# A change to a kernel

A Trainium2 kernel in Tile for eight cores. Each change is traced through the code before it is run; then its result is given, and at the end why.

## The inputs

From the reference program:

~~~python
kernel_name = 'mk_xattn_ffn_d1_seqx_r2_02179f'
~~~

The reference program's inputs, by name, type and shape, before any split over the cores:

~~~text
x: bfloat16 [32, 512, 512]
ctx_1024: bfloat16 [32, 512, 512]
L0_xattn_Wq: bfloat16 [512, 512]
L0_xattn_bq: bfloat16 [512]
L0_xattn_Wk: bfloat16 [512, 512]
L0_xattn_bk: bfloat16 [512]
L0_xattn_Wv: bfloat16 [512, 512]
L0_xattn_bv: bfloat16 [512]
L0_ffn_W: bfloat16 [512, 512]
L0_ffn_b: bfloat16 [512]
L0_ffn_lora_down: bfloat16 [4, 100]
L0_ffn_lora_up: bfloat16 [50, 4]
L0_ffn_down_aux: bfloat16 [100, 512]
L0_ffn_up_aux: bfloat16 [512, 50]
~~~

## The kernel

This version passes the check below.

~~~python
from concourse import mybir
from concourse.bass import MemoryType
from concourse.libnrt import PhysicalAddress, logical_to_physical_core_id
from concourse.masks import make_identity
from concourse.replica_groups import get_dma_mask_from_physical
P = 128
D = 512
T = 4
R = 8
C = D // R
NB = 4
EPS = 1e-5
BF = mybir.dt.bfloat16
F32 = mybir.dt.float32
ALU = mybir.AluOpType
ACTF = mybir.ActivationFunctionType
AX = mybir.AxisListType.X
GROUP = [list(range(8))]
def input_shard_spec():
    every = ("core_a", "core_b", "hbm")
    return {
        "x": (every, None, None),
        "ctx_1024": (every, None, None),
        "L0_xattn_Wk": (None, every),
        "L0_ffn_W": (every, None),
        "L0_ffn_up_aux": (every, None),
    }
def kernel(tc, ins, outs):
    nc = tc.nc
    x, ctx = ins["x"], ins["ctx_1024"]
    V, S, PE, G = nc.vector, nc.scalar, nc.tensor, nc.gpsimd
    outv = outs[0].rearrange("(r b) (t p) d -> b t p r d", b=NB, p=P)
    def tiled(ap):
        return ap.rearrange("(t p) d -> p t d", p=P)
    with (
        tc.sbuf_pool(name="const", bufs=1) as cst,
        tc.tile_pool(name="dr", bufs=1, space=MemoryType.DRAM) as dr,
        tc.sbuf_pool(name="work", bufs=2) as wk,
        tc.sbuf_pool(name="small", bufs=8) as sm,
        tc.psum_pool(name="mm", bufs=6) as pmm,
        tc.psum_pool(name="tp", bufs=2) as ptp,
    ):
        recv_d = dr.tile([2, 7, P, T * D], BF, name="recv_d")
        recv = cst.tile([P, 7, 2, T * D], BF, name="recv")
        xs = [cst.tile([P, T, D], BF, name=f"x{b}") for b in range(NB)]
        xb = [cst.tile([P, T, D], BF, name=f"xb{b}") for b in range(NB)]
        cs = [wk.tile([P, T, D], BF, name="cs") for b in range(NB)]
        wq = cst.tile([P, T, D], BF, name="wq")
        wks = cst.tile([P, T, C], BF, name="wks")
        wvT = cst.tile([P, T, D], BF, name="wvT")
        wvn = cst.tile([P, T, D], BF, name="wvn")
        m_sb = cst.tile([P, T, D], BF, name="m_sb")
        wfs = cst.tile([C, D], BF, name="wfs")
        wcs = cst.tile([C, D], BF, name="wcs")
        m_own = cst.tile([P, T * C + 2], BF, name="m_own")
        m_all = cst.tile([P, R, T * C + 2], BF, name="m_all")
        wf_own = cst.tile([P, T * C], BF, name="wf_own")
        wf_all = cst.tile([P, R, T * C], BF, name="wf_all")
        ident = cst.tile([P, P], BF, name="ident")
        bv_bc = cst.tile([P, D], BF, name="bv_bc")
        b_bc = cst.tile([P, D], BF, name="b_bc")
        bq_c = cst.tile([P, T], BF, name="bq_c")
        c_col = cst.tile([P, T], F32, name="c_col")
        ldT = cst.tile([100, 4], BF, name="ldT")
        lup = cst.tile([50, 4], BF, name="lup")
        dax = cst.tile([100, D], BF, name="dax")
        uas = cst.tile([C, 50], BF, name="uas")
        uasT = cst.tile([50, C], BF, name="uasT")
        t1 = cst.tile([4, D], BF, name="t1")
        wsum = cst.tile([C, 1], F32, name="wsum")
        t1sum = cst.tile([4, 1], F32, name="t1sum")
        t2 = cst.tile([4, C], BF, name="t2")
        eps_c = cst.tile([P, 1], F32, name="eps_c")
        cold = cst.tile([P, D], BF, name="cold")
        junk = cst.tile([P, D], BF, name="junk")
        S.preload_act_table_set("natural_log_exp_and_others")
        V.memset(cold[:], 0.0)
        with nc.allow_non_contiguous_dma(reason="small"):
            nc.sync.dma_start(cs[0][:], tiled(ctx[0]))
            nc.sync.dma_start(wvn[:], tiled(ins["L0_xattn_Wv"]))
            nc.sync.dma_start(wks[:], tiled(ins["L0_xattn_Wk"]))
            nc.sync.dma_start(wq[:], tiled(ins["L0_xattn_Wq"]))
            nc.sync.dma_start(bq_c[:], ins["L0_xattn_bq"].rearrange("(t p) -> p t", p=P))
            nc.sync.dma_start(xs[0][:], tiled(x[0]))
            nc.sync.dma_start(ldT[:], ins["L0_ffn_lora_down"].rearrange("r d -> d r"))
        nc.sync.dma_start(lup[:], ins["L0_ffn_lora_up"][:])
        nc.sync.dma_start(uas[:], ins["L0_ffn_up_aux"][:])
        nc.sync.dma_start(dax[:], ins["L0_ffn_down_aux"][:])
        nc.sync.dma_start(wfs[:], ins["L0_ffn_W"][:])
        nc.sync.dma_start(bv_bc[:], ins["L0_xattn_bv"][:].partition_broadcast(P))
        nc.sync.dma_start(b_bc[:], ins["L0_ffn_b"][:].partition_broadcast(P))
        nc.sync.dma_start(cs[1][:], tiled(ctx[1]))
        nc.sync.dma_start(xs[1][:], tiled(x[1]))
        for b in range(2, NB):
            nc.sync.dma_start(cs[b][:], tiled(ctx[b]))
            nc.sync.dma_start(xs[b][:], tiled(x[b]))
        V.memset(eps_c[:], EPS)
        make_identity(nc, ident[:])
        def land(b, s):
            return recv_d[b, s] if b < 2 else recv[:, s, b - 2, :]
        def prep_m():
            ps = pmm.tile([P, D], F32, name="mm")
            for dt in range(T):
                for e in range(T):
                    PE.matmul(ps[:, dt * C:(dt + 1) * C], wq[:, e, dt * P:(dt + 1) * P], wks[:, e, :], start=e == 0, stop=e == T - 1)
            S.copy(m_own[:, 0:T * C], ps[:, 0:T * C])
            pc = pmm.tile([P, D], F32, name="mm")
            for h in range(2):
                for e in range(T):
                    PE.matmul(pc[h * C:(h + 1) * C, 0:1], wks[:, e, :], bq_c[:, e:e + 1], start=e == 0, stop=e == T - 1)
            hi = m_own[:, T * C:T * C + 1]
            V.tensor_copy(hi, pc[:, 0:1])
            V.tensor_sub(m_own[:, T * C + 1:], pc[:, 0:1], hi)
        def warm(n):
            ps = pmm.tile([P, D], F32, name="mm")
            for _ in range(n):
                PE.matmul(ps[:], cold[:, 0:P], cold[:], start=True, stop=True)
        def f_center_in():
            S.activation(junk[0:C, :], wfs[:], ACTF.Copy, accum_out=wsum[:])
        def f_t1_pe():
            tp = ptp.tile([P, 2, T, P], BF, name="tp")
            PE.transpose(tp[0:50, 0, 0, 0:C], uas[:], ident[0:C, 0:C])
            ps = pmm.tile([P, D], F32, name="mm")
            PE.matmul(ps[0:4, :], ldT[:], dax[:], start=True, stop=True)
            return tp, ps
        def f_t1_act(tp, ps):
            S.copy(uasT[:], tp[0:50, 0, 0, 0:C])
            S.activation(t1[:], ps[0:4, :], ACTF.Copy, accum_out=t1sum[:])
        def f_t2():
            ps = pmm.tile([P, D], F32, name="mm")
            PE.matmul(ps[0:4, 0:C], lup[:], uasT[:], start=True, stop=True)
            S.copy(t2[:], ps[0:4, 0:C])
        def f_t1c():
            V.tensor_scalar(t1sum[:], t1sum[:], 1.0 / D, None, ALU.mult)
            V.tensor_scalar(t1[:], t1[:], t1sum[:], None, ALU.subtract)
            V.tensor_scalar(wsum[:], wsum[:], -1.0 / D, None, ALU.mult)
        def f_w():
            ps = pmm.tile([P, D], F32, name="mm")
            PE.matmul(ps[0:C, :], t2[:], t1[:], start=True, stop=True)
            V.scalar_tensor_tensor(wcs[:], ps[0:C, :], wsum[:], wfs[:], ALU.add, ALU.add)
        def f_wt():
            tp = ptp.tile([P, 2, T, P], BF, name="tp")
            for k in range(T):
                PE.transpose(tp[:, 0, k, 0:C], wcs[:, k * P:(k + 1) * P], ident[0:C, 0:C])
            S.copy(wf_own[:].rearrange("p (k c) -> p k c", k=T), tp[:, 0, :, 0:C])
        def gather(every, own):
            with tc.collective(replica_groups=GROUP, shared_outs=[every[:]], sems=1) as cc:
                cc.remote_dma_broadcast_einops(every[:], own[:], remote_sem=cc.sems[0], repeat="R p f -> S p R f")
                cc.wait_inc(cc.sems[0], 16, acquire=[every[:]])
        def unpack_m():
            for h in range(2):
                half = slice(h * C, (h + 1) * C)
                G.tensor_add(c_col[half, :], m_all[half, h::2, T * C], m_all[half, h::2, T * C + 1])
            for e in range(T):
                G.tensor_copy(
                    m_sb[:, e, :].rearrange("p (k r c) -> p k r c", k=T, r=2),
                    m_all[:, 2 * e:2 * e + 2, 0:T * C].rearrange("p r (k c) -> p k r c", k=T),
                )
        def add_bv(b):
            for t in range(T):
                G.tensor_add(xb[b][:, t, :], xs[b][:, t, :], bv_bc[:])
        def transpose_pair(dst, src, t0, eng, wide=False):
            if wide:
                tp = pmm.tile([P, D], F32, name="mm")[:].bitcast(BF).rearrange("p (j k n) -> p j k n", j=2, k=T)
            else:
                tp = ptp.tile([P, 2, T, P], BF, name="tp")[:]
            for j in range(2):
                for k in range(T):
                    PE.transpose(tp[:, j, k, :], src[:, t0 + j, k * P:(k + 1) * P], ident[:])
            o = dst[:, :, t0 * P:(t0 + 2) * P].rearrange("p k (j n) -> p j k n", j=2)
            if eng is V:
                V.tensor_copy(o, tp)
            else:
                S.copy(o, tp)
        def transpose_tile(dst, src, t):
            tp = ptp.tile([P, T, P], BF, name="tp")
            for k in range(T):
                PE.transpose(tp[:, k, :], src[:, t, k * P:(k + 1) * P], ident[:])
            S.copy(dst[:, :, t * P:(t + 1) * P], tp[:])
        def u_stat(b, t):
            if t == 0:
                st_b[b]["mv"] = sm.tile([P, T, 2], F32, name="mva")
            st = sm.tile([P, 6], F32, name="sta")
            V.bn_stats(st[:], xs[b][:, t, :])
            V.bn_aggr(st_b[b]["mv"][:, t, :], st[:])
        def u_stat_act_sum(b, t):
            mv = st_b[b]["mv"]
            S.activation(junk[:], xs[b][:, t, :], ACTF.Copy, accum_out=mv[:, t, 0:1])
        def u_stat_mean(b, t):
            mv = st_b[b]["mv"]
            nmean = st_b[b]["nm1"] = sm.tile([P, 1], F32, name="nm1", bufs=1)
            V.tensor_scalar(mv[:, t, 0:1], mv[:, t, 0:1], 1.0 / D, None, ALU.mult)
            V.tensor_scalar(nmean[:], mv[:, t, 0:1], -1.0, None, ALU.mult)
        def u_stat_act_sq(b, t):
            mv = st_b[b]["mv"]
            S.activation(junk[:], xs[b][:, t, :], ACTF.Square, bias=st_b[b]["nm1"][:], accum_out=mv[:, t, 1:2])
        def u_rstd(b, t0=0, t1=T, summed=False):
            if t0 == 0:
                st_b[b]["rstd"] = sm.tile([P, T], F32, name="rstda")
            rstd, var = st_b[b]["rstd"], st_b[b]["mv"][:, :, 1]
            if summed:
                S.activation(rstd[:, t0:t1 - 1], var[:, t0:t1 - 1], ACTF.Ln, bias=eps_c[:])
                S.activation(rstd[:, t1 - 1:t1], var[:, t1 - 1:t1], ACTF.Ln, bias=eps_c[:], scale=1.0 / D)
            else:
                S.activation(rstd[:, t0:t1], var[:, t0:t1], ACTF.Ln, bias=eps_c[:])
            S.activation(rstd[:, t0:t1], rstd[:, t0:t1], ACTF.Exp, scale=-0.5)
        def u_xn(b, t):
            if t == 0:
                st_b[b]["xn"] = wk.tile([P, T, D], BF, name="xn", bufs=1)
            d = st_b[b]
            V.tensor_scalar(d["xn"][:, t, :], xs[b][:, t, :], d["mv"][:, t, 0:1], d["rstd"][:, t:t + 1], ALU.subtract, ALU.mult)
        st_b = [dict() for _ in range(NB)]
        def u_ln(b):
            for t in range(T if b > 1 else 0):
                u_stat(b, t)
            u_rstd(b)
            for t in range(T):
                u_xn(b, t)
        def u_ct(b, t0, eng=None):
            if t0 == 0:
                st_b[b]["cT"] = wk.tile([P, T, D], BF, name="cT")
            transpose_pair(st_b[b]["cT"], cs[b], t0, eng or (S if t0 else V))
        def u_xt(b, t0, eng=None):
            if t0 == 0:
                st_b[b]["xT"] = wk.tile([P, T, D], BF, name="xT")
            transpose_pair(st_b[b]["xT"], st_b[b]["xn"], t0, eng or (S if t0 else V))
        def u_v(b, t):
            if t == 0:
                st_b[b]["v"] = wk.tile([P, T, D], BF, name="v", bufs=3)
            ps = mm4(st_b[b]["cT"], t, wvT)
            S.copy(st_b[b]["v"][:, t, :], ps[:])
        def u_q(b, e):
            if e == 0:
                st_b[b]["qT"] = wk.tile([P, T, D], BF, name="qT")
            ps = pmm.tile([P, D], F32, name="mm")
            for k in range(T):
                PE.matmul(ps[:], m_sb[:, e, k * P:(k + 1) * P], st_b[b]["xT"][:, k, :], start=k == 0, stop=k == T - 1)
            V.tensor_scalar(st_b[b]["qT"][:, e, :], ps[:], c_col[:, e:e + 1], None, ALU.add)
        def mm4(lhs, t, rhs):
            ps = pmm.tile([P, D], F32, name="mm")
            for k in range(T):
                PE.matmul(ps[:], lhs[:, k, t * P:(t + 1) * P], rhs[:, k, :], start=k == 0, stop=k == T - 1)
            return ps
        def u_s(b, t):
            d = st_b[b]
            if t == 0:
                for n in ("p", "pT", "x1", "x1T"):
                    d[n] = wk.tile([P, T, D], BF, name=n)
            ps = mm4(d["qT"], t, d["cT"])
            nm = sm.tile([P, 1], F32, name="nm")
            V.reduce_max(nm[:], ps[:], AX, negate=True)
            rs = sm.tile([P, 1], F32, name="rs")
            ri = d["ri", t] = sm.tile([P, 1], F32, name="ri")
            S.activation(d["p"][:, t, :], ps[:], ACTF.Exp, bias=nm[:], accum_out=rs[:])
            V.reciprocal(ri[:], rs[:])
        def u_pt(b, t):
            transpose_tile(st_b[b]["pT"], st_b[b]["p"], t)
        def u_av(b, t):
            d = st_b[b]
            ps = mm4(d["pT"], t, d["v"])
            x1 = d["x1"]
            sx = sm.tile([P, 1], F32, name="sx")
            V.scalar_tensor_tensor(x1[:, t, :], ps[:], d["ri", t][:], xb[b][:, t, :], ALU.mult, ALU.add, accum_out=sx[:])
            nmean = sm.tile([P, 1], F32, name="nmean")
            V.tensor_scalar(nmean[:], sx[:], -1.0 / D, None, ALU.mult)
            ss = sm.tile([P, 1], F32, name="ss")
            d["nmean", t], d["ss", t] = nmean, ss
        def u_x1t(b, t):
            d = st_b[b]
            transpose_tile(d["x1T"], d["x1"], t)
            ss = d["ss", t]
            S.activation(junk[:], d["x1"][:, t, :], ACTF.Square, bias=d["nmean", t][:], accum_out=ss[:])
            r2 = d["r2", t] = sm.tile([P, 1], F32, name="r2")
            S.activation(r2[:], ss[:], ACTF.Ln, bias=eps_c[:], scale=1.0 / D)
            S.activation(r2[:], r2[:], ACTF.Exp, scale=-0.5)
            x1b = d["x1b", t] = wk.tile([P, D], BF, name="x1b")
            V.tensor_add(x1b[:], d["x1"][:, t, :], b_bc[:])
        def u_ffn_last(b, t):
            d = st_b[b]
            for h in range(2):
                cols = slice(h * D // 2, (h + 1) * D // 2)
                ps = pmm.tile([P, D], F32, name="mm")
                for k in range(T):
                    PE.matmul(
                        ps[:, cols], d["x1T"][:, k, t * P:(t + 1) * P],
                        wf_all[:, h * R // 2:(h + 1) * R // 2, k * C:(k + 1) * C], start=k == 0, stop=k == T - 1,
                    )
                V.scalar_tensor_tensor(xb[b][:, t, cols], ps[:, cols], d["r2", t][:], d["x1b", t][:, cols], ALU.mult, ALU.add)
        def u_ffn(b, t):
            d = st_b[b]
            if b * T + t == NB * T - 1:
                return u_ffn_last(b, t)
            ps = pmm.tile([P, D], F32, name="mm")
            for k in range(T):
                PE.matmul(ps[:], d["x1T"][:, k, t * P:(t + 1) * P], wf_all[:, :, k * C:(k + 1) * C], start=k == 0, stop=k == T - 1)
            V.scalar_tensor_tensor(xb[b][:, t, :], ps[:], d["r2", t][:], d["x1b", t][:], ALU.mult, ALU.add)
        def go(f, j):
            if 0 <= j < NB * T:
                f(j // T, j % T)
        def slot(i, fill_a, fill_b):
            go(u_av, i)
            go(u_pt, i + 1)
            for f in fill_a:
                f()
            go(u_ffn, i - 1)
            go(u_s, i + 2)
            go(u_x1t, i)
            for f in fill_b:
                f()
        def front(b):
            if b >= NB:
                return [([], [])] * T
            return [
                ([lambda: u_ln(b), lambda: u_ct(b, 0)], [lambda: u_ct(b, 2), lambda: u_v(b, 0)]),
                ([lambda: u_v(b, 1), lambda: u_xt(b, 0)], [lambda: u_v(b, 2), lambda: u_xt(b, 2)]),
                ([lambda: u_v(b, 3), lambda: u_q(b, 0)], [lambda: u_q(b, 1)]),
                ([lambda: u_q(b, 2)], [lambda: u_q(b, 3)]),
            ]
        with tc.manual_schedule(engines={mybir.EngineType.PE, mybir.EngineType.DVE, mybir.EngineType.Activation, mybir.EngineType.Pool}):
            warm(7)
            u_ct(0, 0)
            u_ct(0, 2, V)
            transpose_pair(wvT, wvn, 0, V, True)
            transpose_pair(wvT, wvn, 2, V, True)
            warm(3)
            prep_m()
            gather(m_all, m_own)
            u_v(0, 0)
            u_stat(0, 0)
            u_stat_act_sum(0, 3)
            u_stat(0, 1)
            u_v(0, 1)
            tp_ps = f_t1_pe()
            u_stat_mean(0, 3)
            u_rstd(0, 0, 2)
            u_stat(0, 2)
            u_stat_act_sq(0, 3)
            u_xn(0, 0)
            u_xn(0, 1)
            u_rstd(0, 2, 4, True)
            f_t1_act(*tp_ps)
            u_xn(0, 2)
            u_xn(0, 3)
            u_v(0, 2)
            u_v(0, 3)
            u_xt(0, 0)
            f_t2()
            u_xt(0, 2, V)
            f_center_in()
            unpack_m()
            f_t1c()
            add_bv(0)
            for t in range(T):
                u_q(0, t)
                if t == 0:
                    f_w()
                if t == 1:
                    f_wt()
                    gather(wf_all, wf_own)
                u_stat(1, t)
            for b in range(1, NB):
                add_bv(b)
        fr = front(1)
        u_s(0, 0)
        for f in fr[0][0]:
            f()
        u_s(0, 1)
        for f in fr[0][1]:
            f()
        u_pt(0, 0)
        for f in fr[1][0] + fr[1][1]:
            f()
        for b in range(NB):
            nf = front(b + 2)
            for t in range(T):
                slot(b * T + t, *(fr[t + 2] if t < 2 else nf[t - 2]))
            fr = nf
        slot(NB * T, [], [])
        pieces = [(b, t, 0, D) for b in range(NB - 1) for t in range(T)]
        pieces += [(NB - 1, t, h, h + D // 2) for t in range(T) for h in (0, D // 2)]
        with tc.collective(replica_groups=GROUP, shared_outs=[recv[:], recv_d[:]], sems=len(pieces)) as cc:
            for arm in tc.SwitchCoreId([mybir.EngineType.Pool, mybir.EngineType.SP], n=128):
                lg = arm.logical
                r = lg % 8
                root = logical_to_physical_core_id(lg - r, arm.node_id_4)
                if r:
                    dst = PhysicalAddress.from_phys(root, node_id=arm.node_id_4)
                    mask = get_dma_mask_from_physical(int(arm) % 128, root)
                    mask = sum(1 << i for i in [i for i in range(16) if mask >> i & 1][:8])
                    for i, (b, t, lo, hi) in enumerate(pieces):
                        cc.remote_dma(
                            land(b, r - 1)[:, t * D + lo:t * D + hi], xb[b][:, t, lo:hi],
                            remote_sem=cc.sems[i], pid=dst.pnc, routing_id=dst.rid, dma_engine_mask=mask,
                        )
                else:
                    cc.wait_entry_barrier(synchronizes=[recv[:], recv_d[:]])
                    for i, (b, t, lo, hi) in enumerate(pieces):
                        nc.sync.dma_start(outv[b, t, :, 0, lo:hi], xb[b][:, t, lo:hi])
                        cols = slice(t * D + lo, t * D + hi)
                        got = recv_d[b][:, :, cols] if b < 2 else recv[:, :, b - 2, cols]
                        cc.wait_inc(cc.sems[i], 7 * 8, acquire=[got])
                        src = got.rearrange("s p d -> p s d") if b < 2 else got
                        nc.sync.dma_start(outv[b, t, :, 1:8, lo:hi], src)
~~~

## The check

Each version is built for the chip and then run in the instruction-level simulator with its race detector on. The run must end, and the outputs must be finite and agree with the reference within bounds. A version can fail by a data race, a semaphore race, a deadlock, NaN or inf, wrong values, a read of memory that it has not written, or a refusal by the build. The simulator fills memory that was never written with NaN and refuses most reads of bytes that still belong to an earlier tile. Tile gives a tile its slot at its first write; tiles of one tag take their slots in the order in which the code first writes them, while other ready work may be reordered; a deadlock over slots is found when the kernel is built.

## Change 1, to the kernel above

~~~diff
--- before.py
+++ after.py
@@ -78,10 +78,10 @@
         with nc.allow_non_contiguous_dma(reason="small"):
             nc.sync.dma_start(cs[0][:], tiled(ctx[0]))
             nc.sync.dma_start(wvn[:], tiled(ins["L0_xattn_Wv"]))
+            nc.sync.dma_start(xs[0][:], tiled(x[0]))
             nc.sync.dma_start(wks[:], tiled(ins["L0_xattn_Wk"]))
             nc.sync.dma_start(wq[:], tiled(ins["L0_xattn_Wq"]))
             nc.sync.dma_start(bq_c[:], ins["L0_xattn_bq"].rearrange("(t p) -> p t", p=P))
-            nc.sync.dma_start(xs[0][:], tiled(x[0]))
             nc.sync.dma_start(ldT[:], ins["L0_ffn_lora_down"].rearrange("r d -> d r"))
         nc.sync.dma_start(lup[:], ins["L0_ffn_lora_up"][:])
         nc.sync.dma_start(uas[:], ins["L0_ffn_up_aux"][:])
@@ -89,11 +89,6 @@
         nc.sync.dma_start(wfs[:], ins["L0_ffn_W"][:])
         nc.sync.dma_start(bv_bc[:], ins["L0_xattn_bv"][:].partition_broadcast(P))
         nc.sync.dma_start(b_bc[:], ins["L0_ffn_b"][:].partition_broadcast(P))
-        nc.sync.dma_start(cs[1][:], tiled(ctx[1]))
-        nc.sync.dma_start(xs[1][:], tiled(x[1]))
-        for b in range(2, NB):
-            nc.sync.dma_start(cs[b][:], tiled(ctx[b]))
-            nc.sync.dma_start(xs[b][:], tiled(x[b]))
         V.memset(eps_c[:], EPS)
         make_identity(nc, ident[:])
         def land(b, s):
@@ -150,9 +145,9 @@
         def unpack_m():
             for h in range(2):
                 half = slice(h * C, (h + 1) * C)
-                G.tensor_add(c_col[half, :], m_all[half, h::2, T * C], m_all[half, h::2, T * C + 1])
+                V.tensor_add(c_col[half, :], m_all[half, h::2, T * C], m_all[half, h::2, T * C + 1])
             for e in range(T):
-                G.tensor_copy(
+                V.tensor_copy(
                     m_sb[:, e, :].rearrange("p (k r c) -> p k r c", k=T, r=2),
                     m_all[:, 2 * e:2 * e + 2, 0:T * C].rearrange("p r (k c) -> p k r c", k=T),
                 )
@@ -319,33 +314,38 @@
         with tc.manual_schedule(engines={mybir.EngineType.PE, mybir.EngineType.DVE, mybir.EngineType.Activation, mybir.EngineType.Pool}):
             warm(7)
             u_ct(0, 0)
-            u_ct(0, 2, V)
+            u_ct(0, 2)
             transpose_pair(wvT, wvn, 0, V, True)
             transpose_pair(wvT, wvn, 2, V, True)
             warm(3)
-            prep_m()
-            gather(m_all, m_own)
             u_v(0, 0)
             u_stat(0, 0)
             u_stat_act_sum(0, 3)
             u_stat(0, 1)
             u_v(0, 1)
-            tp_ps = f_t1_pe()
             u_stat_mean(0, 3)
             u_rstd(0, 0, 2)
             u_stat(0, 2)
             u_stat_act_sq(0, 3)
+            prep_m()
+            gather(m_all, m_own)
+            nc.scalar.dma_start(cs[1][:], tiled(ctx[1]))
             u_xn(0, 0)
             u_xn(0, 1)
             u_rstd(0, 2, 4, True)
-            f_t1_act(*tp_ps)
+            nc.scalar.dma_start(xs[1][:], tiled(x[1]))
+            for b in range(2, NB):
+                nc.sync.dma_start(cs[b][:], tiled(ctx[b]))
+                nc.sync.dma_start(xs[b][:], tiled(x[b]))
+            u_v(0, 2)
             u_xn(0, 2)
             u_xn(0, 3)
-            u_v(0, 2)
+            u_xt(0, 0, V)
             u_v(0, 3)
-            u_xt(0, 0)
+            tp_ps = f_t1_pe()
+            u_xt(0, 2, V)
+            f_t1_act(*tp_ps)
             f_t2()
-            u_xt(0, 2, V)
             f_center_in()
             unpack_m()
             f_t1c()
@@ -376,8 +376,9 @@
                 slot(b * T + t, *(fr[t + 2] if t < 2 else nf[t - 2]))
             fr = nf
         slot(NB * T, [], [])
-        pieces = [(b, t, 0, D) for b in range(NB - 1) for t in range(T)]
-        pieces += [(NB - 1, t, h, h + D // 2) for t in range(T) for h in (0, D // 2)]
+        pieces = [(b, t, 2, 0, D) for b in range(NB - 1) for t in (0, 2)]
+        pieces[-1:] = [(NB - 2, t, 1, 0, D) for t in (2, 3)]
+        pieces += [(NB - 1, t, 1, h, h + D // 2) for t in range(T) for h in (0, D // 2)]
         with tc.collective(replica_groups=GROUP, shared_outs=[recv[:], recv_d[:]], sems=len(pieces)) as cc:
             for arm in tc.SwitchCoreId([mybir.EngineType.Pool, mybir.EngineType.SP], n=128):
                 lg = arm.logical
@@ -387,17 +388,20 @@
                     dst = PhysicalAddress.from_phys(root, node_id=arm.node_id_4)
                     mask = get_dma_mask_from_physical(int(arm) % 128, root)
                     mask = sum(1 << i for i in [i for i in range(16) if mask >> i & 1][:8])
-                    for i, (b, t, lo, hi) in enumerate(pieces):
+                    for i, (b, t, n, lo, hi) in enumerate(pieces):
                         cc.remote_dma(
-                            land(b, r - 1)[:, t * D + lo:t * D + hi], xb[b][:, t, lo:hi],
+                            land(b, r - 1)[:, t * D + lo:(t + n - 1) * D + hi], xb[b][:, t:t + n, lo:hi].rearrange("p t d -> p (t d)") if n > 1 else xb[b][:, t, lo:hi],
                             remote_sem=cc.sems[i], pid=dst.pnc, routing_id=dst.rid, dma_engine_mask=mask,
                         )
                 else:
                     cc.wait_entry_barrier(synchronizes=[recv[:], recv_d[:]])
-                    for i, (b, t, lo, hi) in enumerate(pieces):
-                        nc.sync.dma_start(outv[b, t, :, 0, lo:hi], xb[b][:, t, lo:hi])
-                        cols = slice(t * D + lo, t * D + hi)
+                    for i, (b, t, n, lo, hi) in enumerate(pieces):
+                        for j in range(t, t + n):
+                            nc.sync.dma_start(outv[b, j, :, 0, lo:hi], xb[b][:, j, lo:hi])
+                        cols = slice(t * D + lo, (t + n - 1) * D + hi)
                         got = recv_d[b][:, :, cols] if b < 2 else recv[:, :, b - 2, cols]
                         cc.wait_inc(cc.sems[i], 7 * 8, acquire=[got])
-                        src = got.rearrange("s p d -> p s d") if b < 2 else got
-                        nc.sync.dma_start(outv[b, t, :, 1:8, lo:hi], src)
+                        for j in range(n):
+                            part = got[:, :, j * D:j * D + hi - lo]
+                            src = part.rearrange("s p d -> p s d") if b < 2 else part
+                            nc.sync.dma_start(outv[b, t + j, :, 1:8, lo:hi], src)
~~~

### Trace

1. The diff, hunk by hunk.
 - Load list: `xs[0]` moves ahead of `wks`; the loads of `cs[1]`, `xs[1]`, `cs[2..3]`, `xs[2..3]` leave this place. Tag `cs` has two slots in pool `work`.
 - `unpack_m`: `c_col` and `m_sb` are produced by `V` instead of `G`.
 - Opening sequence: `u_ct(0, 2)` copies on `S`; `prep_m` and the first gather come after two `u_v` calls and the statistics; `cs[1]` and `xs[1]` load from the ACT queue, the rest from SP; `f_t1_pe`/`f_t1_act` move later; `u_xt(0, 0)` copies on `V`. Tags `mm` (6), `tp` (2).
 - `pieces` becomes a five-field list with `n` tiles per piece; `sems=len(pieces)` changes.
 - Sender and receiver index `recv`, `recv_d`, `xb` and `outv` by `t`, `n`, `lo`, `hi`.

2. Load list. `xs[0]` is first read by `u_stat(0, 0)`, and its own load is still above it. Every tensor whose load was removed must have a new one: `cs[1]` and `xs[1]` by `nc.scalar.dma_start`, `b` in 2, 3 by the loop `for b in range(2, NB)`. First readers: `xs[1]` by `u_stat(1, t)`, which comes later; `cs[1]` by `u_ct(1, 0)` in `front(1)`, later; `xs[2]`, `xs[3]` by `add_bv(b)`, at the end of the block. All writes precede their reads in the code, so Tile sees read-after-write edges.

3. Slots of `cs`. First writes in code order: `cs[0]`, `cs[1]` (ACT), `cs[2]`, `cs[3]` (SP). `cs[0]` and `cs[1]` take the two slots. `cs[2]` needs `cs[0]` released; its readers are the transposes of `u_ct(0, 0)` and `u_ct(0, 2)`, early on PE. `cs[3]` needs `cs[1]` released, by `u_ct(1, 0)` and `u_ct(1, 2)` after the block. Can that close a cycle? `add_bv(3)` on Pool reads `xs[3]`, whose load is written after `cs[3]` on SP. Taking SP even in strict code order, the chain is `add_bv(3)` → `xs[3]` → `cs[3]` → `u_ct(1, 2)` → PE, DVE and ACT work before it. That work needs the `m_all` gather and the `wf_own` gather, both ahead of `add_bv(1)` on Pool. It also needs `add_bv(0)` only for `u_av(0, ·)`, later. Nothing before `u_ct(1, 2)` needs Pool work behind `add_bv(3)`. No cycle closes.

4. ACT as issuer. SP and ACT are both HWDGE issuers in the Trainium skill's DMA page, and these are plain copies without cast (`x` and `ctx` were already loaded from SP into the same BF tiles). `cs[1]` goes to a free slot and `xs[1]` is a constant tile, so neither load makes ACT wait for a slot. Neighbours on ACT are the `m_own` copy before and `u_rstd(0, 2, 4, True)` after; they share no bytes with the loads. Completion, not queue position, gates the readers through Tile's semaphores.

5. `unpack_m` on `V`. For h = 1, both inputs start at partition 64: `m_all[half, 1::2, 256]` and `m_all[half, 1::2, 257]`, four values each, output `c_col[64:128, 0:4]`. The Trainium skill's VectorE page warns of two SBUF inputs starting in different quadrants; here they are in the same one, so this is not an instruction of that hazard. Bytes are SBUF, BF in and F32 out. The `tensor_copy` has shapes [128, 4, 2, 64] on both sides, three free dims, legal for one operand. Is the gather's arrival ordered before DVE reads? `cc.wait_inc(cc.sems[0], 16, acquire=[every[:]])` names all of `m_all`, and the DVE read is written after it, so the dependency is on a tile access and not on Pool's queue. PE's reads of `wf_all` take the same form of edge.

6. Manual order of the opening, for a cross-engine cycle.
 - PE: warm, ct0, ct2, wvT pairs, warm, v0, v1, prep_m, v2, xt0, v3, t1, xt2, t2, then q.
 - DVE: ct0 copy, wvT copies, stat0, stat1, mean3, stat2, the `m_own` tail, xn0, xn1, xn2, xn3, xt0 copy, xt2 copy, unpack, t1c.
 - ACT: ct2 copy, v0, sum3, v1, rstd 0–2, sq3, `m_own` copy, cs1, rstd 2–4, xs1, v2, v3, t1 copies, t2, center.
 `u_stat_act_sum(0, 3)` writes `mv`, whose tile `u_stat(0, 0)` creates in the previous call. mean3 waits for sum3; rstd 0–2 waits for stat1, ahead of mean3 on DVE; sq3 waits for mean3's `nm1`; rstd 2–4 waits for stat2 and sq3; xn2 waits for rstd 2–4; xt0 on PE waits for xn0 and xn1; v3 on ACT waits for PE's v3, which is behind xt0. xn0 sits behind the `m_own` tail, which waits only for prep_m on PE. Each edge points backwards in the lists, so the order is consistent.

7. PSUM slots. `tp` order: ct0, ct2, xt0, t1, xt2, later f_wt. xt0 takes ct0's slot and t1 takes ct2's; xt2 needs xt0's copy on DVE, which stands behind xn2 and xn3 and so waits for rstd 2–4, or t1's copy on ACT, and neither waits for xt2. t1's slot is freed by `f_t1_act`, before `f_wt` asks. `mm` order: warm, two wide, warm, v0, v1, prep `ps`, prep `pc`, v2, v3, t1, t2. v2 is the ninth and takes a slot freed by then; t2 is the twelfth and takes one of the older slots. Does t1's `ps` held until `f_t1_act` matter? Only f_t2 follows it before release, with older slots free. Bank conflicts between tiles live at the same time are excluded, as these hold distinct banks.

8. Values of the moved calculations. `f_t2` reads `uasT` after `f_t1_act`; `f_t1c` reads `t1sum` and `wsum` after `f_t1_act` and `f_center_in`; `f_w` comes later. `u_xt(0, 2, V)` reads `xn` tiles 2 and 3 after `u_xn(0, 2)` and `u_xn(0, 3)`. The arithmetic is unchanged.

9. `pieces`. The first comprehension gives (0,0), (0,2), (1,0), (1,2), (2,0), (2,2), all n = 2. `pieces[-1:] = ...` replaces the last with (2,2) and (2,3), n = 1. Then eight halves for b = 3. Total 7 + 8 = 15 semaphores, every tile covered once. Is any tile lost? b = 2 has tiles 0–1, 2, 3: no.

10. Sender. First piece: destination columns 0:1·512+512 = 0:1024, source `xb[0][:, 0:2, 0:512]` merged to [128, 1024], contiguous. (1,2): 1024:2048. (2,3), n = 1: 1536:2048, source [128, 512]. Last: (3,3,1,256,512): 1792:2048, source [128, 256]. Shapes agree. The merged read covers two tiles, so both `u_ffn` writes are dependencies.

11. Receiver. Each piece is still one remote DMA per sender over an eight-engine mask on 128 partitions; seven senders give 7 · 8 = 56, matching `wait_inc(..., 7 * 8)`. Sender and receiver enumerate the same list, so index i pairs. `got` for (0,2) is `recv_d[0][:, :, 1024:2048]`; `part` for j = 0 is 0:512, for j = 1 is 512:1024, going to `outv[0, 2]` and `outv[0, 3]`. For halves `part` is 0:256, all of `got`. For b = 2 the layout is [P, 7, cols], already p, s, d. All reads lie within the acquired range, one semaphore per piece, so no other piece's increments can meet a wait. The local copies `outv[b, j, :, 0]` use t and t + 1.

12. Forecast. The riskiest new access is DVE reading `m_all`, filled by other cores; `acquire=[every[:]]` closes it. Next is the late `cs[3]` load inside the manual block, closed in step 3 because `u_ct(1, 2)` needs nothing behind `add_bv(3)`. How the builder treats SP instructions inside a block that does not list SP is not printed; both strict and free order resolve. No fault was found; a pass is forecast.

Verdict before the run: it passes the check (chance of passing: 86 in 100).

### Result

The version passed the check.

## Why change 1 passed

A near version deadlocked:

~~~text
concourse.bass_interp.DeadlockException: Deadlock detected!
Tile cs_122 (needed by I-297, InstDMACopy from kernel.py::335) is waiting for a slot of tag 'cs' (without tag= or offset=, a tile's tag is its name) of pool 'work' (bufs=2); all of that tag's slots are held by cs_123, cs_124.
If the tiles on a line above must be live at the same time, raise bufs= for their tag or give some of them another tag.
Core 0, ins I-301, InstActivation from kernel.py::200 deadlocked waiting for instruction I-297, InstDMACopy from kernel.py::335 to start in instruction I-301
[cut]
~~~

From that version to this one:

~~~diff
--- before.py
+++ after.py
@@ -90,7 +90,4 @@
         nc.sync.dma_start(bv_bc[:], ins["L0_xattn_bv"][:].partition_broadcast(P))
         nc.sync.dma_start(b_bc[:], ins["L0_ffn_b"][:].partition_broadcast(P))
-        for b in range(2, NB):
-            nc.sync.dma_start(cs[b][:], tiled(ctx[b]))
-            nc.sync.dma_start(xs[b][:], tiled(x[b]))
         V.memset(eps_c[:], EPS)
         make_identity(nc, ident[:])
@@ -338,4 +335,7 @@
             u_rstd(0, 2, 4, True)
             nc.scalar.dma_start(xs[1][:], tiled(x[1]))
+            for b in range(2, NB):
+                nc.sync.dma_start(cs[b][:], tiled(ctx[b]))
+                nc.sync.dma_start(xs[b][:], tiled(x[b]))
             u_v(0, 2)
             u_xn(0, 2)
~~~

The weakest place is tag `cs`, with `bufs=2` in pool `work` for four tiles. Tile gives slots in the order of first writes in the code. Here the order is `cs[0]`, `cs[1]`, then `cs[2]` and `cs[3]`, because the loop `for b in range(2, NB)` stands below `nc.scalar.dma_start(cs[1][:], tiled(ctx[1]))`. `cs[1]` therefore takes the second slot at once. `cs[2]` needs only `cs[0]` back, released by `u_ct(0, 0)` and `u_ct(0, 2)`. `cs[3]` waits on SP for `u_ct(1, 0)` and `u_ct(1, 2)`, and nothing before those needs `cs[3]`.

The near version kept that loop above the manual block. `cs[2]` took the second slot and `cs[3]` the one `cs[0]` gave back, so `cs[1]` came last. The message says so: `cs_122` waits while `cs_123` and `cs_124` hold the slots. Their readers, `u_ct(2, ·)` and `u_ct(3, ·)`, come after `u_ct(1, ·)`, which reads `cs[1]`. The load of `cs[1]` is on ACT inside the scheduled block, so an Activation behind it, I-301, waits for I-297 to start, and the work that would free a slot cannot be reached. The message names the slots and the ACT wait; the rest of the cycle is read from the code.

The original kernel loaded `cs[1]` before `cs[2]`, all on SP. The rule on slots comes from the check's description.

The trace in hindsight. Step 3 decided it: it listed first writes as `cs[0]`, `cs[1]`, `cs[2]`, `cs[3]` and followed `cs[3]` back to `u_ct(1, 2)`; step 4 added that `cs[1]` "goes to a free slot". One statement in step 3 is false but harmless: the work before `u_ct(1, 2)` does not need the `wf_own` gather, because `wf_all` is first read by `u_ffn` in `slot(1, ...)`, which comes later; the `m_all` gather is needed. The recounts hold: 15 pieces, 56 increments, v2 as the ninth `mm` tile, last columns 1792:2048. Step 12 left open how SP instructions inside the block are treated, a builder behaviour not printed; the simulator pass settles that this order builds and completes there. It settles nothing about the chip.

To carry over. When loads of tiles sharing a tag are moved onto different queues or past a manual block, list the tag's first writes in code order and check that each late load waits only for a slot whose readers do not stand behind that load on an in-order engine.
